# A change to a kernel

A Trainium2 kernel in raw Bass. Each change is traced through the code before it is run; then its result is given, and at the end why.

## The inputs

From the reference program:

~~~python
kernel_name = 'mk_prb_d1_jaxref_r8_73f4d4'
~~~

The reference program's inputs, by name, type and shape:

~~~text
L0_attn_hidden_states: float32 [32, 256, 128]
L0_attn_ln1_g: float32 [128]
L0_attn_ln1_b: float32 [128]
L0_attn_ln2_g: float32 [128]
L0_attn_ln2_b: float32 [128]
L0_attn_q_U: float32 [128, 16, 48]
L0_attn_q_V: float32 [16, 48, 8]
L0_attn_q_b: float32 [16, 8]
L0_attn_k_U: float32 [128, 16, 48]
L0_attn_k_V: float32 [16, 48, 8]
L0_attn_k_b: float32 [16, 8]
L0_attn_v_U: float32 [128, 16, 48]
L0_attn_v_V: float32 [16, 48, 8]
L0_attn_v_b: float32 [16, 8]
L0_attn_out_U: float32 [128, 96]
L0_attn_out_V: float32 [96, 128]
L0_attn_out_b: float32 [128]
L0_attn_fc1_U: float32 [128, 64]
L0_attn_fc1_V: float32 [64, 512]
L0_attn_fc1_b: float32 [512]
L0_attn_fc2_U: float32 [512, 64]
L0_attn_fc2_V: float32 [64, 128]
L0_attn_fc2_b: float32 [128]
L0_ffn_Wr: float32 [128, 9]
L0_ffn_Wg: float32 [9, 128, 352]
L0_ffn_Wu: float32 [9, 128, 352]
L0_ffn_Wd: float32 [9, 352, 128]
~~~

## The kernel

This version passes the check below. Parts that the changes do not touch are left out, as marked.

~~~python
import math
from collections import namedtuple
from contextlib import ExitStack
import concourse.bass as bass
from concourse import mybir
F32 = mybir.dt.float32
F32R = mybir.dt.float32r
BF16 = mybir.dt.bfloat16
I32 = mybir.dt.int32
U32 = mybir.dt.uint32
ALU = mybir.AluOpType
ACT = mybir.ActivationFunctionType
# ... lines 13 to 17 left out
TPC = CHUNK // P
# ... lines 19 to 38 left out
    chunks = tokens // CHUNK
# ... lines 40 to 87 left out
    def two(self, name, shape, dtype=F32):
# ... lines 89 to 91 left out
    def sem(self, name):
        return self.stack.enter_context(self.nc.semaphore(f"{self.prefix}_{name}"))
    def two_sems(self, name):
        return [self.sem(f"{name}{k}") for k in range(2)]
def inverse_root(dve, step, x, y, bits, tmp):
    step(dve.tensor_scalar(bits, x.bitcast(I32), 1, None, ALU.arith_shift_right))
    step(dve.tensor_scalar(y.bitcast(I32), bits, -1.0, float(0x5F3759DF), ALU.mult, ALU.add))
    for _ in range(3):
        step(dve.tensor_tensor(tmp, y, y, ALU.mult))
        step(dve.scalar_tensor_tensor(out=tmp, in0=tmp, scalar=-0.5, in1=x, op0=ALU.mult, op1=ALU.mult))
        step(dve.scalar_tensor_tensor(out=y, in0=tmp, scalar=1.5, in1=y, op0=ALU.add, op1=ALU.mult))
def first_and_attention(nc, env):
    w = env["w"]
    tokens, tiles, chunks, slot_tiles, slots = env["tokens"], env["tiles"], env["chunks"], env["slot_tiles"], env["slots"]
# ... lines 106 to 117 left out
    with ExitStack() as stack:
# ... lines 119 to 165 left out
        x_all = home[:, 0:tiles * P].rearrange("p (n d) -> p n d", d=P)
# ... lines 167 to 175 left out
        earlier = after_x.take([tiles, EXPERTS], tiles)
# ... lines 177 to 179 left out
        count_f, run_tiles, end_a, end_b, base = (after_x.take([EXPERTS]) for _ in range(5))
        count_i = after_x.take([EXPERTS], P, I32)
        slot_f = after_x.take([tiles, 2])
        past = after_x.take([slot_tiles, EXPERTS], 1)
        expert_f, tile_no = (after_x.take([slot_tiles], 1) for _ in range(2))
        under_qk = Room(qk_parts[:].bitcast(F32))
        u_in = [under_qk.take([HEADS * RANK_QKV]) for _ in "qkv"]
        stats = under_qk.take([tiles, 6])
        under_k = Room(under_k_words[:])
        ut = [under_k.take([4 * P], PR) for _ in range(6)]
        under_ctx_t = Room(ctx_t[:])
        fc1_v, ut_fc2 = under_ctx_t.take([HID], RANK_MLP), under_ctx_t.take([HCH * P], RANK_MLP)
        under_xs = Room(xs[1][:].rearrange("p t k w -> p (t k w)"))
        raw_w1, raw_qkv, out_v = under_xs.take([HID]), under_xs.take([3, P]), under_xs.take([P], RANK_OUT)
        under_xn = Room(xn_both[:])
        v_in = [under_xn.take([PAIRS, 2 * DH], PR) for _ in "qkv"]
        ut_small = under_xn.take([2 * P])
        fc2_u, out_u = under_xn.take([HCH, RANK_MLP]), under_xn.take([RANK_OUT])
        under_h = Room(h[0][:])
        fc1_u, fc2_v = under_h.take([RANK_MLP]), under_h.take([P], RANK_MLP)
        under_ctx = Room(ctx[:].rearrange("p t d -> p (t d)"))
        b_rows, v_b = (under_ctx.take([P]) for _ in range(2))
        under_turned = Room(ctx_turned[:])
        w_router = under_turned.take([32])
        ln1_g, ln1_b, ln2_g, ln2_b, q_b, k_b, g_q = (under_turned.take([1]) for _ in range(7))
        fc1_b = under_turned.take([HCH])
        under_probs = Room(probs[:].rearrange("p n c -> p (n c)"))
        xn_made = [under_probs.take([TPC, P]) for _ in range(2)]
        xnr = [under_probs.take([TPC, P]) for _ in range(2)]
        xt_made = [under_probs.take([CHUNK]) for _ in range(2)]
        by_expert = [under_probs.take([P]) for _ in range(2)]
        mean, var, tmp, rstd, rstd2, std2, both_rstd = (under_probs.take([tiles]) for _ in range(7))
        root_bits = under_probs.take([tiles], P, I32)
        blank = xs[0][:].rearrange("p t k w -> p (t k) w")
        assert FILL == 2 * TPC
        def xt_of(c):
            return xt[c][:] if c < 2 else xt_made[c % 2]
        bank = [t_ps[0][:], t_ps[1][:], m_ps[0][:], m_ps[1][:], pv_ps[:, 0:CHUNK], pv_ps[:, CHUNK:2 * CHUNK], free_ps[0][:], free_ps[1][:]]
        turn_ps, score_ps = bank[4:6], bank[0:2]
        XL = 4
        x_loaded = [s.sem(f"x_loaded{k}") for k in range(XL)]
        mats_loaded, vectors_loaded, biases_loaded = s.sem("mats_loaded"), s.sem("vectors_loaded"), s.sem("biases_loaded")
        qkv_loaded, experts_loaded = s.sem("qkv_loaded"), s.sem("experts_loaded")
        router_cleared, router_loaded = s.sem("router_cleared"), s.sem("router_loaded")
        zero_filled, spare_ready = s.sem("zero_filled"), s.sem("spare_ready")
# ... lines 225 to 231 stand in the diff
        logits_ready, logits_copied = s.sem("logits_ready"), s.sem("logits_copied")
        route, gap_ready, gap_exped = (s.sem(n) for n in ("route", "gap_ready", "gap_exped"))
        tile_counted, count_copied, counted = (s.sem(n) for n in ("tile_counted", "count_copied", "counted"))
        half_copied, slots_ready, routed_all = (s.sem(n) for n in ("half_copied", "slots_ready", "routed_all"))
        const_ready, cleared, ones_ready = s.sem("const_ready"), s.sem("cleared"), s.sem("ones_ready")
        v_cleared, other_cleared = s.sem("v_cleared"), s.sem("other_cleared")
        xt_loaded, xn_loaded, xs_loaded = s.two_sems("xt_loaded"), s.two_sems("xn_loaded"), s.two_sems("xs_loaded")
        q_done, k_done, v_done = s.sem("q_done"), s.sem("k_done"), s.sem("v_done")
        q_hi_ready, k_hi_ready = s.sem("q_hi_ready"), s.sem("k_hi_ready")
        q_split, k_split, v_ready = s.sem("q_split"), s.sem("k_split"), s.sem("v_ready")
        stack_free, k_stack_free, k_stack_started = s.sem("stack_free"), s.sem("k_stack_free"), s.sem("k_stack_started")
        q_stacked, k_stacked = ([s.two_sems(f"{n}_stacked_seq{b}_") for b in range(2)] for n in "qk")
        max_started = s.sem("max_started")
        max_scores, max_taken = s.sem("max_scores"), s.sem("max_taken")
        max_turned, max_copied = s.sem("max_turned"), s.sem("max_copied")
        max_stacked = s.two_sems("max_stacked")
        scores_done, exp_done = s.sem("scores_done"), s.sem("exp_done")
        pv_done, ctx_copied = s.sem("pv_done"), s.sem("ctx_copied")
        ctx_back, inv_ready, ctx_ready = s.sem("ctx_back"), s.sem("inv_ready"), s.sem("ctx_ready")
        ctx_again, ctx_turned_ready = s.sem("ctx_again"), s.sem("ctx_turned_ready")
        out_done, h_done, h_stored = s.sem("out_done"), s.sem("h_done"), s.two_sems("h_stored")
        x_out_ready, slot_ready = s.sem("x_out_ready"), s.sem("slot_ready")
        rows_ready, w_hi_ready = s.sem("rows_ready"), s.sem("w_hi_ready")
        scatter_started, scattered = s.sem("scatter_started"), s.two_sems("scattered")
        N_MATS, N_VECTORS, N_QKV = 6, 4 + 2 * LANES + 2, 3 + 6
        N_FIRST = 4 + EXPERTS + 1
        FILLS = slots // (FILL * P)
        assert slots % (FILL * P) == 0
        FILLS_LATE = 2 * TPC
        W_PARTS = 2 + len(FF_CHUNKS)
        W_FROM = 3
        N_FOLD_ACT, N_FOLD_PE = 21, 11
        MAX_FROM = 8
        EARLY = 2 * UNITS - MAX_FROM
        MAX_SLOTS = {(MAX_FROM + m) % (2 * UNITS): [(int(m < EARLY), m)] for m in range(2 * UNITS)}
        SPLIT_SLOTS = range(2, 2 + 2 * EXPERTS, 2)
        HALVES = 2 * UNITS // 2
        STACK_AT = 5
        assert UNITS // TPC * STACK_AT >= UNITS
        Q_AT, K_AT, V_AT = (3, 7), (4, 8), 6
        MAX_AT = 9
        LOOP_MAX = chunks - MAX_AT
# ... lines 274 to 276 left out
        with nc.Block() as block:
            @block.sync
            def _(sp):
                n = tiles // XL
                for k in range(XL):
                    sp.dma_start(x_all[:, k * n:(k + 1) * n, :], env["x_tiles"][:, k * n:(k + 1) * n, :]).then_inc(x_loaded[k], 16)
# ... lines 283 to 296 left out
                def store_xn(c):
                    sp.wait_ge(xn_ready, c + 1)
# ... lines 299 to 397 left out
                for b in range(2):
                    store_h(at(chunks // 2 - 1, 1), b)
                    sp.wait_ge(h_stored[b], 16 * (chunks + 1))
                sp.wait_ge(biases_loaded, 32)
                sp.wait_ge(experts_loaded, 16 * W_PARTS * EXPERTS)
            @block.gpsimd
            def _(pool):
                for k in range(3):
                    pool.memset(v_in[k], 0.0).then_inc(diag_cleared, 1)
                pool.memset(w_router, 0.0).then_inc(router_cleared, 1)
                pool.memset(ident[:], 0.0).then_inc(first_ready, 1)
                pool.memset(ones, 1.0).then_inc(first_ready, 1)
                pool.wait_ge(first_ready, 2)
                pool.affine_select(out=ident[:], in_=ident[:], compare_op=ALU.not_equal, fill=1.0, base=0,
                                   pattern=[[-1, P]], channel_multiplier=1).then_inc(first_ready, 1)
                pool.affine_select(out=earlier_of, in_=ones, compare_op=ALU.is_ge, fill=0.0, base=-1,
                                   pattern=[[1, P]], channel_multiplier=-1).then_inc(first_ready, 1)
                pool.memset(blank, 0.0).then_inc(spare_ready, 1)
                pool.memset(q_stack[0].bitcast(F32), 0.0).then_inc(cleared, 1)
                pool.wait_ge(spare_ready, 1)
                pool.iota(blank[:, :, ROW_AT].bitcast(I32), pattern=[[1, FILL]], base=2 * tokens, channel_multiplier=FILL).then_inc(spare_ready, 1)
                pool.memset(mask_st[:], 0.0).then_inc(const_ready, 1)
                pool.memset(mask_ts[:], 0.0).then_inc(const_ready, 1)
                pool.wait_ge(first_ready, 4)
                pool.tensor_copy(ident_b[:], ident[:]).then_inc(const_ready, 1)
                pool.wait_ge(const_ready, 2)
                pool.affine_select(out=mask_st[:], in_=mask_st[:], compare_op=ALU.is_ge, fill=MASKED, base=P,
                                   pattern=[[-1, SEQ]], channel_multiplier=1).then_inc(const_ready, 1)
                pool.affine_select(out=mask_ts[:], in_=mask_ts[:], compare_op=ALU.is_ge, fill=MASKED, base=0,
                                   pattern=[[0, LANES], [1, P]], channel_multiplier=-1).then_inc(const_ready, 1)
                pool.memset(v_ones[0][:], 1.0).then_inc(v_cleared, 1)
                def fill(k):
                    pool.dma_start(env["slot_x"][k * FILL * P:(k + 1) * FILL * P, :].rearrange("(p n) d -> p (n d)", p=P),
                                   blank.rearrange("p n d -> p (n d)")).then_inc(zero_filled, 16)
                pool.wait_ge(spare_ready, 2)
                pool.wait_ge(x_loaded[XL - 1], 16)
                for k in range(FILLS - FILLS_LATE):
                    fill(k)
                pool.memset(q_stack[1].bitcast(F32), 0.0).then_inc(other_cleared, 1)
                def stack_k(c, b):
                    pool.wait_ge(k_split, c.index + 1)
                    pool.sem_inc(k_stack_started, 1)
                    cols = slice(b * SEQ, (b + 1) * SEQ)
# ... lines 441 to 453 stand in the diff
                    if c == 4:
                        pool.iota(tile_no_i, pattern=[[1, slot_tiles]], base=0, channel_multiplier=0).then_inc(first_ready, 1)
                        pool.iota(row_of[:], pattern=[[2 * P, tiles], [1, 2]], base=0, channel_multiplier=2).then_inc(rows_ready, 1)
                    if c == K_AT[0] + 4:
                        stack_k(at(0, 0), 0)
                    if c == K_AT[0] + 5:
# ... lines 460 to 466 stand in the diff
                pool.wait_ge(ones_ready, 2)
                pool.memset(v_ones[1][:], 1.0).then_inc(v_cleared, 1)
                def add_bias(p):
                    pool.wait_ge(xn_loaded[p.parity], 16 * (p.turn + 1))
                    pool.sem_inc(scatter_started, 1)
                    pool.tensor_tensor(xn[p.parity], xn[p.parity], out_bias[:].unsqueeze(1).to_broadcast([P, TPC, P]), ALU.add).then_inc(x_out_ready, 1)
                def number_rows(c):
                    if c.index >= 2:
                        pool.wait_ge(scattered[c.parity], 16 * 2 * TPC * c.turn)
                    pool.sem_inc(scatter_started, 1)
                    pool.tensor_copy(slot_now[c.parity][:], slot_of[:, ds(c.index * 2 * TPC, 2 * TPC)]).then_inc(slot_ready, 1)
                    pool.tensor_copy(xs[c.parity][:, :, :, ROW_AT].bitcast(I32),
                                     row_of[:, ds(c.index * 2 * TPC, 2 * TPC)].rearrange("p (t k) -> p t k", k=2)).then_inc(slot_ready, 1)
                    pool.wait_ge(xs_loaded[c.parity], 32 * (c.turn + 1))
                    pool.wait_ge(slot_ready, 2 * (c.index + 1))
                    pool.sem_inc(scatter_started, 1)
                def scatter(c, col):
                    t, k = divmod(col, 2)
                    pool.indirect_dma_start(env["slot_x"][:], bass.IndirectOffsetOnAxis(ap=slot_now[c.parity][:, col:col + 1], axis=0),
                                            xs[c.parity][:, t, k, :], None).then_inc(scattered[c.parity], 16)
                def after_scores(p, slot):
                    pool.wait_ge(scores_done, 2 * UNITS * p.index + slot)
                    pool.sem_inc(scatter_started, 1)
                def step(half, d):
                    p = at(half, d)
                    first, last = p.index == 0, p.index == last_chunk
                    two_ahead = p.index < last_chunk - 1
                    if not last:
                        if not first:
                            pool.wait_ge(scores_done, 2 * UNITS * p.index)
                            pool.sem_inc(k_stack_free, 1)
                        stack_k(at(half, d + 1), 1)
                    add_bias(p)
                    if first:
                        for k in range(FILLS_LATE):
                            if k > 0:
                                after_scores(p, UNITS // TPC * k // 2)
                            fill(FILLS - FILLS_LATE + k)
                        after_scores(p, UNITS // TPC * STACK_AT)
                        stack_k(at(half, d + 2), 0)
                        return
                    if p.index == 1:
                        pool.wait_ge(slots_ready, 1)
# ... lines 510 to 522 left out
                pool.wait_ge(rows_ready, 1)
# ... lines 524 to 529 left out
                step(chunks // 2 - 1, 0)
                step(chunks // 2 - 1, 1)
                for k in range(2):
                    pool.wait_ge(scattered[k], 16 * 2 * TPC * (chunks // 2))
            @block.scalar
            def _(act):
                act.wait_ge(x_loaded[0], 16)
                for k, n in enumerate("qkv"):
                    act.dma_start(u_in[k], w[f"{n}_U"].rearrange("d h r -> d (h r)")).then_inc(qkv_loaded, 16)
                act.wait_ge(diag_cleared, 3)
                for k, n in enumerate("qkv"):
                    by_pair = w[f"{n}_V"].rearrange("(j two) r e -> two r j e", two=2)
                    for b in range(2):
                        act.dma_start(v_in[k][b * RANK_QKV:(b + 1) * RANK_QKV, :, b * DH:(b + 1) * DH],
                                      by_pair[b]).then_inc(qkv_loaded, 16)
                act.wait_ge(router_cleared, 1)
                act.dma_start(w_router[:, 0:EXPERTS], w["Wr"]).then_inc(router_loaded, 16)
                for dst, name in ((ln1_g, "ln1_g"), (ln1_b, "ln1_b"), (ln2_g, "ln2_g"), (ln2_b, "ln2_b")):
                    act.dma_start(dst, w[name].rearrange("(p o) -> p o", o=1), allow_slow_non_contiguous=True).then_inc(vectors_loaded, 16)
                for r in range(6):
                    act.wait_ge(fold_pe, r + 1)
                    act.copy(ut[r], bank[r][0:PR, :]).then_inc(fold_act, 1)
                act.wait_ge(fold_pe, 7)
                for k in range(2):
                    act.copy(raw_qkv[:, k, :].rearrange("p (i e g) -> p g i e", i=LANES, e=DH),
                             bank[6][:, k * P:(k + 1) * P].rearrange("p (g i e) -> p g i e", i=LANES, e=DH)).then_inc(fold_act, 1)
                act.copy(raw_qkv[:, 2, :], bank[6][:, 2 * P:3 * P]).then_inc(fold_act, 1)
                act.wait_ge(fold_pe, 8)
                act.copy(ut_small[0:RANK_OUT, 0:P], bank[7][0:RANK_OUT, 0:P]).then_inc(fold_act, 1)
                act.copy(ut_small[0:RANK_MLP, P:2 * P], bank[7][0:RANK_MLP, P:2 * P]).then_inc(fold_act, 1)
                act.wait_ge(fold_pe, 9)
                act.copy(ut_fc2, bank[0][0:RANK_MLP, :]).then_inc(fold_act, 1)
                act.wait_ge(vectors_loaded, 16 * N_VECTORS)
                act.mul(g_q, ln1_g, float(DH) ** -0.5).then_inc(fold_act, 1)
                act.wait_ge(fold_pe, 10)
                act.copy(wo[:], bank[1][:, 0:P]).then_inc(fold_act, 1)
                act.copy(raw_w1, bank[2]).then_inc(fold_act, 1)
                act.copy(w2[:].rearrange("p c d -> p (c d)"), bank[3]).then_inc(fold_act, 1)
                act.wait_ge(fold_act, 16)
                act.activation(wq[:], raw_qkv[:, 0, :], ACT.Identity, scale=g_q).then_inc(fold_act, 1)
                act.activation(wk[:], raw_qkv[:, 1, :], ACT.Identity, scale=ln1_g).then_inc(fold_act, 1)
                act.activation(wv[:], raw_qkv[:, 2, :], ACT.Identity, scale=ln1_g).then_inc(fold_act, 1)
                act.activation(w1[:], raw_w1, ACT.Identity, scale=ln2_g).then_inc(fold_act, 1)
# ... lines 573 to 579 stand in the diff
                def copy_xt(c):
                    act.wait_ge(xt_turned, c + 1)
                    if c >= 4:
                        act.wait_ge(xt_stored[c % 2], 16 * (c // 2 - 1))
                    act.copy(xt_of(c), turn_ps[c % 2]).then_inc(xt_ready, 1)
                def copy_by_expert(c):
                    act.wait_ge(routed_t, c + 1)
                    if c >= 2:
                        act.wait_ge(logits_ready, c - 1)
                    act.copy(by_expert[c % 2], score_ps[c % 2][:, 0:P]).then_inc(by_expert_ready, 1)
                def high_q(c, bank):
                    act.wait_ge(q_done, c.index + 1)
                    if c.index >= 2:
                        for b in range(2):
                            act.wait_ge(q_stacked[b][c.parity], 16 * Q_STACKS * c.turn)
                    act.activation(q_hi[c.parity], free_ps[bank][:], ACT.Identity, bias=q_bias[:]).then_inc(q_hi_ready, 1)
                def high_k(c, bank):
                    act.wait_ge(k_done, c.index + 1)
                    if c.index >= 1:
                        prev = (1 - c.parity, c.turn if c.parity else c.turn - 1)
                        for b in range(2):
                            act.wait_ge(k_stacked[b][prev[0]], 16 * K_STACKS * (prev[1] + 1))
                    act.activation(k_hi, free_ps[bank][:], ACT.Identity, bias=k_bias[:]).then_inc(k_hi_ready, 1)
                act.wait_ge(xn_ready, 1)
                normalise_again(0)
                act.wait_ge(xn_ready, 2)
                normalise_again(1)
                copy_xt(0)
                for c in range(chunks):
                    if c + 2 < chunks:
                        act.wait_ge(xn_ready, c + 3)
                        normalise_again(c + 2)
                    for k in range(2):
                        if c == Q_AT[k] + 1:
                            act.wait_ge(bias_ready, 4)
                            high_q(at(0, k), 1 - k)
                        if c == K_AT[k] + 1:
                            high_k(at(0, k), k)
                    if c + 1 < chunks:
                        copy_xt(c + 1)
                    copy_by_expert(c)
                def copy_max(c, b, bank):
                    act.wait_ge(max_turned, 2 * c.index + b + 1)
# ... lines 623 to 631 left out
                    act.wait_ge(pv_done, HALVES // 2 * seq + GROUPS + 1 + k)
                    if k == 0 and not (isinstance(seq, int) and seq == 0):
                        act.wait_ge(ctx_back, 2 * seq)
                    act.copy(ctx_t[:, k * CHUNK:(k + 1) * CHUNK], pv_ps[:, k * CHUNK:(k + 1) * CHUNK]).then_inc(ctx_copied, 1)
                def copy_turned(seq, bank):
                    act.wait_ge(ctx_again, seq + 1)
                    if not (isinstance(seq, int) and seq == 0):
                        act.wait_ge(out_done, seq)
                    act.copy(ctx_turned[:], free_ps[bank][:, 0:SEQ]).then_inc(ctx_turned_ready, 1)
                def step(half, d):
                    p, far = at(half, d), at(half, d + 2)
                    x = p.index
                    first = isinstance(x, int) and x == 0
                    two_left = isinstance(x, int) and x >= last_chunk - 1
                    for slot in range(2 * UNITS):
                        exp_unit(p, slot)
                        if isinstance(x, int) and x == last_chunk and slot in SPLIT_SLOTS:
                            e = SPLIT_SLOTS.index(slot)
                            act.copy(w_hi[:, e, :], w_gate_up[:, e, :].bitcast(F32)).then_inc(w_hi_ready, 1)
                        if slot == 4 and first:
                            act.wait_ge(gap_ready, 1)
                            act.activation(gap_exp, gap, ACT.Exp).then_inc(gap_exped, 1)
                        if x == last_chunk and slot == 1:
                            act.wait_ge(experts_loaded, 16 * W_PARTS * EXPERTS)
                        if slot == 1 and not first:
                            copy_context(2 * x - 1, 1)
                        if slot == 8 and not first:
                            copy_turned(2 * x - 1, bank_of(3, d))
                        if slot == 9:
                            copy_max(p, 1, bank_of(4, d))
                        if slot == 11:
                            copy_context(2 * x, 0)
                        if slot == 12 and not two_left:
                            high_q(far, bank_of(6, d))
                        if slot == 13:
                            copy_context(2 * x, 1)
                        if slot == 14 and not two_left:
                            high_k(far, bank_of(7, d))
                        if slot == 20:
                            copy_turned(2 * x, bank_of(10, d))
                        if slot == 21 and not (isinstance(x, int) and x == last_chunk):
                            copy_max(at(half, d + 1), 0, bank_of(11, d))
                        if slot == 23:
# ... lines 675 to 681 stand in the diff
                step(0, 0)
                for half in range(0, chunks // 2 - 2):
                    step(half, 1)
                    step(half, 2)
                step(chunks // 2 - 2, 1)
                step(chunks // 2 - 1, 0)
                step(chunks // 2 - 1, 1)
                copy_context(2 * chunks - 1, 1)
                copy_turned(2 * chunks - 1, bank_of(3, 2))
            @block.tensor
            def _(pe):
                pe.wait_ge(first_ready, 4)
                pe.wait_ge(qkv_loaded, 16 * N_QKV)
                for r in range(6):
                    for j in range(4):
                        pair = 4 * (r % 2) + j
                        last = pe.transpose(bank[r][0:PR, j * P:(j + 1) * P], u_in[r // 2][:, pair * PR:(pair + 1) * PR], ident[:])
                    last.then_inc(fold_pe, 1)
                for r in range(6):
                    pe.wait_ge(fold_act, r + 1)
                    for j in range(4):
                        pair = 4 * (r % 2) + j
                        col = (r // 2) * P + pair * 2 * DH
                        last = pe.matmul(bank[6][:, col:col + 2 * DH], ut[r][:, j * P:(j + 1) * P],
                                         v_in[r // 2][:, pair, :], start=True, stop=True)
                last.then_inc(fold_pe, 1)
                pe.wait_ge(mats_loaded, 16 * N_MATS)
                pe.transpose(bank[7][0:RANK_OUT, 0:P], out_u, ident[:])
                pe.transpose(bank[7][0:RANK_MLP, P:2 * P], fc1_u, ident[:]).then_inc(fold_pe, 1)
                for c in range(HCH):
                    last = pe.transpose(bank[0][0:RANK_MLP, c * P:(c + 1) * P], fc2_u[:, c, :], ident[:])
                last.then_inc(fold_pe, 1)
                pe.wait_ge(fold_act, 12)
                pe.matmul(bank[1][:, 0:P], ut_small[0:RANK_OUT, 0:P], out_v, start=True, stop=True)
                pe.matmul(bank[2], ut_small[0:RANK_MLP, P:2 * P], fc1_v, start=True, stop=True)
                for c in range(HCH):
                    last = pe.matmul(bank[3][:, c * P:(c + 1) * P], ut_fc2[:, c * P:(c + 1) * P], fc2_v, start=True, stop=True)
                last.then_inc(fold_pe, 1)
                pe.wait_ge(fold_act, N_FOLD_ACT)
                pe.matmul(bank[6][:, 0:1], raw_qkv[:, 0, :], ln1_b, start=True, stop=True)
                pe.matmul(bank[6][:, 1:2], raw_qkv[:, 1, :], ln1_b, start=True, stop=True)
                for c in range(HCH):
                    pe.matmul(bank[6][:, 2 + c:3 + c], raw_w1[:, c * P:(c + 1) * P], ln2_b, start=True, stop=True)
# ... lines 725 to 731 stand in the diff
                        last = pe.transpose(turn_ps[c % 2][:, t * P:(t + 1) * P], xnr[c % 2][:, t, :], ident[:])
                    last.then_inc(xt_turned, 1)
                def score(c):
                    pe.wait_ge(xt_ready, c + 1)
                    if c >= 2:
                        pe.wait_ge(logits_copied, c - 1)
                    for t in range(TPC):
                        last = pe.matmul(score_ps[c % 2][32 * t:32 * t + 32, 0:P], w_router, xt_of(c)[:, t * P:(t + 1) * P], start=True, stop=True,
                                         skip_group_check=True)
                    last.then_inc(routed_t, 1)
                def score_back(c):
                    pe.wait_ge(by_expert_ready, c + 1)
                    pe.transpose(score_ps[c % 2][:, P:2 * P], by_expert[c % 2], ident[:]).then_inc(logits_ready, 1)
                def count_tiles(bank):
                    pe.wait_ge(gap_ready, 1)
                    for e in range(EXPERTS):
                        last = pe.matmul(free_ps[bank][0:tiles, e:e + 1], chosen[:, :, e], ones[:, 0:1], start=True, stop=True)
                    last.then_inc(tile_counted, 1)
                def count_all(bank):
                    pe.wait_ge(count_copied, 1)
                    pe.matmul(free_ps[bank][:, EXPERTS:2 * EXPERTS], ones[0:tiles, :], tile_count, start=True, stop=True)
                def count_half(bank, k):
                    part, to = slice(k * half_cols, (k + 1) * half_cols), slice(CHUNK - half_cols, CHUNK)
                    if k == 0:
                        pe.wait_ge(count_copied, 2)
                    else:
                        pe.wait_ge(half_copied, 1)
                    pe.matmul(free_ps[bank][:, to], earlier_of, chosen.rearrange("p t e -> p (t e)")[:, part], start=True, stop=False)
                    pe.matmul(free_ps[bank][:, to], ones[0:tiles, :], earlier.rearrange("k t e -> k (t e)")[:, part],
                              start=False, stop=True).then_inc(counted, 1)
                def project_q(c, bank, free, n):
                    if c.index < 2:
                        pe.wait_ge(xt_ready, c.index + 1)
                    else:
                        pe.wait_ge(xt_loaded[c.parity], 16 * c.turn)
                    pe.wait_ge(free, n) if n is not None else None
                    pe.matmul(free_ps[bank][:], wq[:], xt[c.parity][:], start=True, stop=True).then_inc(q_done, 1)
                def project_k(c, bank, free, n):
                    pe.wait_ge(free, n) if n is not None else None
                    pe.matmul(free_ps[bank][:], wk[:], xt[c.parity][:], start=True, stop=True).then_inc(k_done, 1)
                def project_v(c, bank, free, n):
                    pe.wait_ge(free, n)
                    for t in range(TPC):
# ... lines 775 to 964 left out
            def _(dve):
                n = tiles // XL
                for k in range(XL):
                    dve.wait_ge(x_loaded[k], 16)
                    for t in range(k * n, (k + 1) * n):
                        dve.bn_stats(stats[:, t, :], x_all[:, t, :]).then_inc(stats_done, 1)
# ... lines 971 to 976 left out
                step(dve.tensor_tensor(mean, stats[:, :, 1], stats[:, :, 4], ALU.add))
                step(dve.tensor_tensor(tmp, stats[:, :, 1], stats[:, :, 4], ALU.subtract))
                step(dve.tensor_tensor(var, stats[:, :, 2], stats[:, :, 5], ALU.add))
                step(dve.tensor_tensor(tmp, tmp, tmp, ALU.mult))
                step(dve.tensor_scalar(var, var, 1.0 / P, None, ALU.mult))
                step(dve.scalar_tensor_tensor(out=var, in0=tmp, scalar=0.25, in1=var, op0=ALU.mult, op1=ALU.add))
                step(dve.tensor_scalar(mean, mean, 0.5, None, ALU.mult))
                step(dve.tensor_scalar(std2, var, 1.0, None, ALU.mult))
                step(dve.tensor_scalar(var, var, LN_EPS, None, ALU.add))
                inverse_root(dve, step, var, rstd, root_bits, tmp)
                step(dve.tensor_tensor(var, rstd, rstd, ALU.mult))
                step(dve.tensor_tensor(var, var, std2, ALU.mult))
                step(dve.tensor_scalar(var, var, LN_EPS, None, ALU.add))
                inverse_root(dve, step, var, rstd2, root_bits, tmp)
                step(dve.tensor_tensor(both_rstd, rstd, rstd2, ALU.mult))
                dve.sem_inc(ln_ready, 1)
                step(dve.tensor_tensor(std2, var, rstd2, ALU.mult))
                def normalise_x(c):
                    if c >= 2:
                        dve.wait_ge(xn_stored[c % 2], 16 * (c // 2))
                        dve.wait_ge(xnr_act, c - 1)
                    for t in range(TPC):
                        tile = c * TPC + t
                        last = dve.tensor_scalar(xn_made[c % 2][:, t, :], x_all[:, tile, :], mean[:, tile:tile + 1], rstd[:, tile:tile + 1],
                                                 ALU.subtract, ALU.mult)
                    last.then_inc(xn_ready, 1)
                def copy_logits(c):
                    dve.wait_ge(logits_ready, c + 1)
                    dve.tensor_tensor(logits[:, c * TPC:(c + 1) * TPC, :], score_ps[c % 2][:, P:2 * P].rearrange("p (t e) -> p t e", e=32)[:, :, 0:EXPERTS],
                                      std2[:, c * TPC:(c + 1) * TPC].unsqueeze(2).to_broadcast([P, TPC, EXPERTS]), ALU.mult).then_inc(logits_copied, 1)
                def add_biases():
                    dve.wait_ge(fold_pe, N_FOLD_PE)
                    dve.wait_ge(vectors_loaded, 16 * N_VECTORS)
                    dve.tensor_scalar(q_bias[:], bank[6][:, 0:1], q_b, float(DH) ** -0.5, ALU.add, ALU.mult).then_inc(bias_ready, 1)
                    dve.tensor_tensor(k_bias[:], bank[6][:, 1:2], k_b, ALU.add).then_inc(bias_ready, 1)
                    dve.tensor_tensor(mlp_bias[:], bank[6][:, 2:2 + HCH], fc1_b, ALU.add).then_inc(bias_ready, 1)
                    dve.tensor_tensor(v_bias[:], bank[6][:, P:2 * P], v_b, ALU.add).then_inc(bias_ready, 1)
                def over_experts(a):
                    return a.unsqueeze(2).to_broadcast([P, tiles, EXPERTS])
                def routing_links():
                    routed = [0]
                    def link(ins):
                        routed[0] += 1
                        ins.then_inc(route, 1)
# ... lines 1021 to 1027 stand in the diff
                        link(dve.tensor_reduce(top[k], rest, AX.X, ALU.max))
                        yield
                        linked()
                        link(dve.tensor_tensor(work, rest, over_experts(top[k]), ALU.is_equal))
                        yield
                        linked()
                        link(dve.tensor_tensor(work, work, rev_e, ALU.mult))
                        yield
                        linked()
                        link(dve.tensor_reduce(key, work, AX.X, ALU.max))
                        yield
                        linked()
                        link(dve.tensor_tensor(pick[k], rev_e, over_experts(key), ALU.is_equal))
                        yield
                        linked()
                        if k == 0:
                            link(dve.scalar_tensor_tensor(out=left, in0=pick[0], scalar=LOWEST, in1=logits, op0=ALU.mult, op1=ALU.add))
                            yield
                            linked()
                    link(dve.tensor_tensor(chosen, pick[0], pick[1], ALU.add))
                    dve.tensor_tensor(gap, top[1], top[0], ALU.subtract).then_inc(gap_ready, 1)
                    yield
                    dve.wait_ge(tile_counted, 1)
                    dve.tensor_copy(tile_count, free_ps[1][0:tiles, 0:EXPERTS]).then_inc(count_copied, 1)
                    yield
                    dve.wait_ge(count_copied, 1)
                    dve.tensor_tensor(earlier, tile_count.unsqueeze(1).to_broadcast([tiles, tiles, EXPERTS]),
                                      earlier_of[0:tiles, 0:tiles].unsqueeze(2).to_broadcast([tiles, tiles, EXPERTS]), ALU.mult).then_inc(count_copied, 1)
                    yield
                    dve.wait_ge(gap_exped, 1)
                    linked()
                    link(dve.tensor_scalar(gap_sum, gap_exp, 1.0, None, ALU.add))
                    link(dve.tensor_copy(tile_no, tile_no_i))
                    yield
                    linked()
                    link(dve.reciprocal(mix[:, :, 0], gap_sum))
                    yield
                    dve.wait_ge(counted, 1)
                    link(dve.tensor_scalar(count_f, free_ps[1][:, EXPERTS:2 * EXPERTS], float(P - 1), None, ALU.add))
                    dve.tensor_copy(work[:, 0:tiles // 2, :], free_ps[1][:, CHUNK - half_cols:].rearrange("p (t e) -> p t e", e=EXPERTS)).then_inc(half_copied, 1)
                    yield
                    linked()
                    link(dve.tensor_copy(count_i, count_f))
                    link(dve.tensor_tensor(mix[:, :, 1], mix[:, :, 0], gap_exp, ALU.mult))
# ... lines 1072 to 1088 left out
                    link(dve.tensor_tensor(base, e_src, run_tiles, ALU.subtract))
                    yield
                    linked()
                    link(dve.tensor_scalar(base, base, float(P), None, ALU.mult))
# ... lines 1093 to 1098 left out
                    for k in range(2):
                        link(dve.tensor_tensor(pick[k], pick[k], work, ALU.mult))
# ... lines 1101 to 1124 left out
                def low_q(c, bank):
                    dve.wait_ge(q_hi_ready, c.index + 1)
                    dve.scalar_tensor_tensor(out=q_lo[c.parity], in0=free_ps[bank][:], scalar=q_bias[:], in1=q_hi[c.parity].bitcast(F32),
                                             op0=ALU.add, op1=ALU.subtract).then_inc(q_split, 1)
                def low_k(c, bank):
                    dve.wait_ge(k_hi_ready, c.index + 1)
                    dve.scalar_tensor_tensor(out=k_lo, in0=free_ps[bank][:], scalar=k_bias[:], in1=k_hi.bitcast(F32),
                                             op0=ALU.add, op1=ALU.subtract).then_inc(k_split, 1)
# ... lines 1133 to 1150 left out
                def normalise(seq, t, bank):
# ... lines 1152 to 1158 left out
                    dve.tensor_tensor(ctx[:, t, :].rearrange("p (h e) -> p h e", e=DH), rows[:, :, 0:DH],
                                      ctx_inv[:, t, :].unsqueeze(2).to_broadcast([P, HEADS, DH]), ALU.mult).then_inc(ctx_ready, 1)
# ... lines 1161 to 1168 left out
                def step(half, d):
# ... lines 1170 to 1175 left out
                    for slot in range(2 * UNITS):
# ... lines 1177 to 1194 left out
                        if last and slot - 1 in SPLIT_SLOTS:
                            e = SPLIT_SLOTS.index(slot - 1)
                            dve.wait_ge(w_hi_ready, e + 1)
                            dve.tensor_tensor(w_gate_up[:, e, :], w_gate_up[:, e, :].bitcast(F32), w_hi[:, e, :].bitcast(F32), ALU.subtract)
# ... lines 1199 to 1240 left out
def experts_and_mlp(nc, env):
# ... lines 1242 to 1248 left out
    chunks, tiles = env["chunks"], env["tiles"]
# ... lines 1250 to 1252 left out
    with ExitStack() as stack:
# ... lines 1254 to 1273 left out
        mean, var, tmp, rstd = (s.sb(n, [P, tiles]) for n in ("mean", "var", "tmp", "rstd"))
# ... lines 1275 to 1306 left out
        with nc.Block() as block:
# ... lines 1308 to 1347 left out
            def _(pool):
# ... lines 1349 to 1369 left out
                pool.tensor_tensor(w1_lo[:], w1[:], w1_hi[:].bitcast(F32), ALU.subtract).then_inc(w1_split, 1)
# ... lines 1371 to 1563 left out
            def _(dve):
                def low_x(c, early=False):
# ... lines 1566 to 1568 left out
                    dve.tensor_tensor(x_lo[c.parity][:], x_ps[c.parity][:, 0:P], x_hi[c.parity][:].bitcast(F32), ALU.subtract).then_inc(x_split, 1)
                def gated(c, early=False):
# ... lines 1571 to 1573 left out
                    dve.tensor_tensor(hidden[c.parity][:], gate[c.parity][:], up_ps[c.parity][:, 0:FF], ALU.mult).then_inc(hidden_done, 1)
# ... lines 1575 to 1579 left out
                def ln2_links():
# ... lines 1581 to 1583 left out
                    dve.tensor_tensor(mean[:], parts[:, :, 1], parts[:, :, 4], ALU.add).then_inc(ln_step, 1)
                    dve.tensor_tensor(tmp[:], parts[:, :, 1], parts[:, :, 4], ALU.subtract).then_inc(ln_step, 1)
# ... lines 1586 to 1588 left out
                    dve.tensor_tensor(tmp[:], tmp[:], tmp[:], ALU.mult).then_inc(ln_step, 1)
                    dve.tensor_scalar(var[:], var[:], 1.0 / P, LN_EPS, ALU.mult, ALU.add).then_inc(ln_step, 1)
                    dve.tensor_scalar(mean[:], mean[:], 0.5, None, ALU.mult).then_inc(ln_step, 1)
                    yield
                    dve.wait_ge(ln_step, 6)
                    dve.scalar_tensor_tensor(out=var[:], in0=tmp[:], scalar=0.25, in1=var[:], op0=ALU.mult, op1=ALU.add).then_inc(ln_step, 1)
# ... lines 1595 to 1599 left out
                    dve.tensor_scalar(y.bitcast(I32), bits, -1.0, float(0x5F3759DF), ALU.mult, ALU.add).then_inc(ln_step, 1)
                    done = 9
                    for _ in range(3):
                        yield
                        dve.wait_ge(ln_step, done)
                        dve.tensor_tensor(tmp[:], y, y, ALU.mult).then_inc(ln_step, 1)
                        yield
                        dve.wait_ge(ln_step, done + 1)
                        dve.scalar_tensor_tensor(out=tmp[:], in0=tmp[:], scalar=-0.5, in1=var[:], op0=ALU.mult, op1=ALU.mult).then_inc(ln_step, 1)
                        yield
                        dve.wait_ge(ln_step, done + 2)
                        dve.scalar_tensor_tensor(out=y, in0=tmp[:], scalar=1.5, in1=y, op0=ALU.add, op1=ALU.mult).then_inc(ln_step, 1)
# ... lines 1612 to 1615 left out
                def normalise(c, early=False):
# ... lines 1617 to 1619 left out
                    for t in range(TPC):
                        tile = c.index * TPC + t
                        last = dve.tensor_scalar(hn[c.parity][:, t, :], h[c.parity][:, t, :], mean[:, ds(tile, 1)], rstd[:, ds(tile, 1)],
                                                 ALU.subtract, ALU.mult)
                    last.then_inc(hn_ready, 1)
                def low(c, early=False):
# ... lines 1626 to 1628 left out
                    dve.tensor_tensor(hn_lo[c.parity][:], t_ps[c.parity][:], hn_hi[c.parity][:].bitcast(F32), ALU.subtract).then_inc(hn_split, 1)
                def add_up(quad, d):
# ... lines 1631 to 1643 left out
                    for k in range(2):
                        for t in range(TPC):
                            last = dve.scalar_tensor_tensor(out=sums[:, t, :], in0=rows[d % AHEAD][:, 2 * t + k, :], scalar=mix_cols[:, ds(c.index * 2 * TPC + 2 * t + k, 1)],
                                                            in1=sums[:, t, :], op0=ALU.mult, op1=ALU.add)
# ... lines 1648 to 1708 left out
~~~

## The check

Each version is built for the chip and then run in the instruction-level simulator with its race detector on. The run must end, and the outputs must be finite and agree with the reference within bounds. A version can fail by a data race, a semaphore race, a deadlock, NaN or inf, wrong values, a read of memory that it has not written, or a refusal by the build. The simulator fills memory that was never written with NaN and refuses most reads of bytes that still belong to an earlier tile. The race detector takes semaphore waits and drains, with what follows from them, as order. Queue order serves between TensorE's matmuls and transposes, except in the row-tile case below; on another engine it does not order a compute instruction's write after an earlier compute instruction's read, whatever the distance. It also counts as data races, when nothing orders them, two engines on one PSUM bank and 32-partition quadrant, reads included; two matmuls from different row tiles of one tiling mode into one bank and quadrant; and two Pool instructions in which different Q7 cores both read or both write the same 16 partitions, the cores being counted from each operand's start partition. A wait on an engine's compute instruction covers its earlier compute instructions. Most reads of SBUF or PSUM bytes last written under another tensor's name are refused, padding included.

## Change 1, to the kernel above

~~~diff
--- before.py
+++ after.py
@@ -225,7 +225,7 @@
         first_ready, diag_cleared = s.sem("first_ready"), s.sem("diag_cleared")
         fold_pe, fold_act, bias_ready = s.sem("fold_pe"), s.sem("fold_act"), s.sem("bias_ready")
         stats_done, ln_step, ln_ready = s.sem("stats_done"), s.sem("ln_step"), s.sem("ln_ready")
-        xn_ready, xnr_act, xnr_pool = s.sem("xn_ready"), s.sem("xnr_act"), s.sem("xnr_pool")
+        xn_ready, xnr_act = s.sem("xn_ready"), s.sem("xnr_act")
         xt_turned, xt_ready = s.sem("xt_turned"), s.sem("xt_ready")
         xn_stored, xt_stored = s.two_sems("xn_stored"), s.two_sems("xt_stored")
         routed_t, by_expert_ready = s.sem("routed_t"), s.sem("by_expert_ready")
@@ -441,13 +441,9 @@
                     for part, k in enumerate((k_hi, k_lo, k_hi)):
                         pool.dma_start(k_stack[c.parity][32 * part:32 * part + 32, :, cols].bitcast(F32),
                                        k[:, cols].bitcast(F32)).then_inc(k_stacked[b][c.parity], 16)
-                pool.wait_ge(ln_ready, 1)
                 for c in range(chunks):
                     if c >= 2:
                         pool.wait_ge(xt_turned, c - 1)
-                    tile = c * TPC + TPC - 1
-                    pool.tensor_scalar(xnr[c % 2][:, TPC - 1, :], x_all[:, tile, :], mean[:, tile:tile + 1], both_rstd[:, tile:tile + 1],
-                                       ALU.subtract, ALU.mult).then_inc(xnr_pool, 1)
                     if c == 3:
                         for e in range(EXPERTS):
                             pool.memset(rev_e[:, :, e], float(EXPERTS - e)).then_inc(first_ready, 1)
@@ -460,7 +456,7 @@
                         stack_k(at(0, 0), 1)
                     if c == K_AT[1] + 4:
                         stack_k(at(0, 1), 0)
-                pool.wait_ge(xnr_pool, chunks)
+                pool.wait_ge(rows_ready, 1)
                 pool.memset(k_stack[0][ROWS:ROWS + 1].bitcast(F32), 1.0).then_inc(ones_ready, 1)
                 pool.wait_ge(ones_ready, 1)
                 pool.memset(k_stack[1][ROWS:ROWS + 1].bitcast(F32), 1.0).then_inc(ones_ready, 1)
@@ -573,7 +569,7 @@
                 act.wait_ge(first_ready, 4)
                 act.activation(b_rows, ones, ACT.Identity, scale=ln1_b).then_inc(fold_act, 1)
                 def normalise_again(c):
-                    for t in range(TPC - 1):
+                    for t in range(TPC):
                         tile = c * TPC + t
                         last = act.activation(xnr[c % 2][:, t, :], xn_made[c % 2][:, t, :], ACT.Identity, scale=rstd2[:, tile:tile + 1])
                     last.then_inc(xnr_act, 1)
@@ -675,7 +671,6 @@
                             copy_context(2 * x + 1, 0)
                 copy_max(at(0, 0), 0, 0)
                 act.wait_ge(logits_copied, chunks)
-                act.wait_ge(xnr_pool, chunks)
                 for k in range(2):
                     act.wait_ge(xn_stored[k], 16 * chunks // 2)
                     act.wait_ge(xt_stored[k], 16 * (chunks // 2 - 1))
@@ -725,7 +720,6 @@
                 pe.matmul(bank[6][:, P:2 * P], b_rows, raw_qkv[:, 2, :], start=True, stop=True).then_inc(fold_pe, 1)
                 def turn(c):
                     pe.wait_ge(xnr_act, c + 1)
-                    pe.wait_ge(xnr_pool, c + 1)
                     if c >= 2:
                         pe.wait_ge(xt_ready, c - 1)
                     for t in range(TPC):
@@ -1021,7 +1015,7 @@
                     def linked():
                         dve.wait_ge(route, routed[0])
                     dve.wait_ge(logits_copied, chunks)
-                    dve.wait_ge(xnr_pool, chunks)
+                    dve.wait_ge(xnr_act, chunks)
                     dve.wait_ge(xn_ready, chunks)
                     dve.wait_ge(first_ready, N_FIRST)
                     for k, rest in enumerate((logits, left)):
~~~

### Trace

**Step 1. The hunks in order.**
- H1: semaphore `xnr_pool` is no longer made.
- H2: Pool loses `wait_ge(ln_ready, 1)` and the per-chunk `tensor_scalar`, which wrote `xnr[c % 2][:, TPC-1, :]` from `x_all`, `mean` and `both_rstd` and incremented `xnr_pool`.
- H3: before the `k_stack[0][ROWS:ROWS+1]` memset, Pool waits `rows_ready >= 1` instead of `xnr_pool >= chunks`.
- H4: `normalise_again` covers `range(TPC)`, so ACT also writes the last tile of `xnr`.
- H5: ACT drops its `xnr_pool` wait before the main phase.
- H6: PE `turn(c)` drops its `xnr_pool` wait.
- H7: DVE routing waits `xnr_act >= chunks` instead of `xnr_pool >= chunks`.

**Step 2. Value of the moved tile.** Pool computed `(x - mean) * both_rstd`, and `both_rstd` is `rstd * rstd2`. ACT now computes `Identity(rstd2 * xn_made)`, where `xn_made` is `(x - mean) * rstd`. These agree up to fp32 rounding. Does DVE fill the last tile of `xn_made`? `normalise_x` runs `for t in range(TPC)`, so tile index `c * TPC + TPC - 1` is written. The `scale=rstd2[:, tile:tile+1]` operand is a [P, 1] pointer in SBUF, the form already used for the other tiles. The column lies inside `take([tiles])`. The value is right.

**Step 3. Read after write on ACT.** Is `rstd2` complete before ACT reads it? ACT waits `xn_ready` at 1, 2, then `c + 3`. The increment sits on the last `tensor_scalar` of `normalise_x(c)`, and a wait on it covers DVE's earlier instructions, the second `inverse_root` included. Chunk 0 needs 1, chunk 1 needs 2, and chunk `chunks-1` is normalised at loop index `chunks-3` with `xn_ready >= chunks`. All producers are covered.

**Step 4. Reuse of `xn_made`.** At c=2, DVE overwrites `xn_made[0]` after `xn_stored[0] >= 16` and `xnr_act >= 1`. The increment of `xnr_act` is on `last`, which is now t = TPC-1, so the new read is inside what it covers. At the final chunk the wait is `xnr_act >= chunks-2`, meaning chunk `chunks-3`, the previous user of that buffer. Had the increment stayed on an earlier tile this would race, but `last.then_inc` follows the loop.

**Step 5. Reuse of `xnr`.** Pool used `xt_turned >= c-1` before writing at c. What orders ACT's write of chunk c+2 against PE's read in `turn(c)`? For c=0, `normalise_again(2)` comes after `copy_xt(0)`, which waited `xt_turned >= 1`. For c=1, iteration 0 ran `copy_xt(1)`, which waited `xt_turned >= 2`, before `normalise_again(3)`. For a middle c=5, iteration 4 ran `copy_xt(5)` with `xt_turned >= 6`. The last write, chunk `chunks-1`, follows `copy_xt(chunks-3)`. Every slot is read before it is overwritten, and the wait covers all tiles.

**Step 6. PE `turn`.** `pe.wait_ge(xnr_act, c + 1)` now covers all the tiles, TPC-1 included. Did the dropped wait also order PE after Pool's earlier work? `ident` is closed by `pe.wait_ge(first_ready, 4)`. `ident_b`, the masks, `q_stack` and `v_ones` have `const_ready`, `cleared`, `other_cleared` and `v_cleared`. Their waits stand in left-out lines, so whether each reader waits by itself is not shown. This is a residual risk.

**Step 7. Pool after the removed `ln_ready` wait.** Which Pool writes relied on it? Rev_e memsets occur at c=3 after `xt_turned >= 2`, which follows `xnr_act` and so `xn_ready` and all layer-norm statistics. The iotas at c=4 need `xt_turned >= 3`. The stacking at 7 and 8 waits `k_split`. Nothing of substance is issued at c=0 or 1 any more. `ln_ready` still receives an increment, with no printed waiter left, which harms nothing.

**Step 8. Pool core overlap at the `k_stack` memset.** The memset starts at partition `ROWS` and covers one partition, so its core, counted from the start partition, can differ from that of full-height Pool writes. The Trainium skill's GPSIMD page says consecutive Pool instructions are not a barrier between Q7 cores. So does `rows_ready >= 1` cover all earlier Pool compute? In queue order: rev_e memsets (c=3), `tile_no_i` iota, then `row_of` iota with `rows_ready` (c=4). After that only waits, `sem_inc` and `dma_start` in `stack_k` remain. The `row_of` iota is the last compute instruction, and a wait on it covers the previous ones. Then `ones_ready` 1 and 2 separate the two memsets and `v_ones[1]`. The replaced wait is sufficient because the per-chunk `tensor_scalar` is gone.

**Step 9. Can `rows_ready` hang or be ambiguous?** It is incremented once, at c=4. `K_AT` and the trips at 7 and 8 require more chunks than that. The loop is unrolled Python, so the iota precedes the wait. A later `rows_ready` wait is at the same value. No hang and no second increment is printed.

**Step 10. `first_ready` increments.** Waits at 4 sit on PE and ACT, and the increments 5 and up follow `xt_turned >= 2`, which needs PE and ACT past those waits. DVE needs `N_FIRST = 4 + EXPERTS + 1`, exactly the total. Its coverage of `rev_e` and `tile_no_i` does not depend on `xnr_pool`.

**Step 11. H7 on DVE.** Routing already waits `logits_copied >= chunks`, itself downstream of all turns. `xnr_act` reaches exactly `chunks`, one per call, at ACT loop index `chunks-3` at the latest. ACT does not need routing for that. If `after_x` reuses `x_all`, its readers are now only `bn_stats` and `normalise_x`, and `xn_ready >= chunks` covers both. The layout line is left out.

**Step 12. H5: `probs` over `xnr`, `xn_made` and `rstd2`.** ACT's `exp_unit` writes after ACT's own reads, and queue order does not serve. The last `normalise_again(chunks-1)` increments `xnr_act`; PE `turn(chunks-1)` waits it and increments `xt_turned`; ACT's `copy_xt(chunks-1)` waits `xt_turned >= chunks`. That chain orders the reads. PE's reads are in it too, DVE's are under `logits_copied >= chunks`, and the stores under `xn_stored`. Pool no longer touches `mean` or `both_rstd`.

**Step 13. Names.** Every printed use of `xnr_pool` is removed. Left-out lines are stated as untouched and would have had to change otherwise.

**Step 14. Weighing.** No printed line shows a fault. The riskiest new access is ACT's write of the last `xnr` tile, closed by `act.wait_ge(xt_turned, c + 1)` in `copy_xt`; next is the partition-`ROWS` memset, closed by `rows_ready` on the last Pool compute instruction. The remaining doubt is an ordering that some unseen line took only through `xnr_pool`. The forecast is a pass.

Verdict before the run: it passes the check (chance of passing: 88 in 100).

### Result

The version passed the check. It also gave the right result on a Trainium2 chip.

## Why change 1 passed

A near version failed with a data race:

~~~text
RaceCondition: Serialization hazard (Pool instruction with Q7 core 6 writing SBUF partitions 96-111 then Pool instruction with Q7 core 0 writing SBUF partitions 96-111): the earlier instruction is Pool instruction #43 and engine Pool is only synchronized with Pool instructions through #22 when the current instruction issues; two Q7 cores both reading, or both writing, the same 16 SBUF partitions at the same time can corrupt data and hang the Pool engine (seen on trn2 hardware). Make the Pool engine wait for the earlier instruction's completion before it issues the current one.
Earlier instruction:
[cut]
~~~

From that version to this one:

~~~diff
--- before.py
+++ after.py
@@ -457,4 +457,5 @@
                     if c == K_AT[1] + 4:
                         stack_k(at(0, 1), 0)
+                pool.wait_ge(rows_ready, 1)
                 pool.memset(k_stack[0][ROWS:ROWS + 1].bitcast(F32), 1.0).then_inc(ones_ready, 1)
                 pool.wait_ge(ones_ready, 1)
~~~

The risk lies in Pool's first memset after the chunk loop, `pool.memset(k_stack[0][ROWS:ROWS + 1].bitcast(F32), 1.0)`. Cores are counted from the operand's start partition (a settled fact that the message also shows), so this one-partition write runs on core 0, while a full-height Pool write reaches partitions 96-111 with core 6. The message states the deciding rule: two Q7 cores both writing the same 16 partitions need a wait for the earlier instruction's completion. The Trainium skill's GPSIMD page agrees that consecutive Pool instructions are no barrier between cores.

The old wait on `xnr_pool` went with Pool's `tensor_scalar`. Its replacement is `pool.wait_ge(rows_ready, 1)`. That semaphore is incremented by the `row_of` iota at `c == 4`, Pool's last compute instruction before the memset; only waits, `sem_inc` and `dma_start` follow it. Under the check's rule the wait covers Pool's earlier compute instructions too.

The near version lacks just that line. Its message has core 6, then core 0, writing 96-111, with Pool synchronized only through #22 and the earlier write at #43. That pair is likely the `row_of` iota, or one close before it, and this memset; the cut message does not name them.

For the tile moved to ACT, `xt_turned` in `copy_xt` orders PE's reads before each reuse of `xnr`.

The trace in hindsight. The forecast was right. Step 8 decided it: it found the start-partition core count and showed that `rows_ready` sits on the last Pool compute instruction before the memset. The near version's message confirms that this wait is needed.

Step 7 is false in "The stacking at 7 and 8", and step 9 in "the trips at 7 and 8": `K_AT` is `(4, 8)`, so `stack_k` is called at c = 8, 9 and 12. Neither conclusion changes, since all three come after the iota at c = 4.

Step 6 rested on left-out waits and step 11 on a left-out layout line. The pass settles both doubts for the check, and the chip run gave the right result.

To carry over. When a Pool instruction and its semaphore are removed, find the next Pool write whose operand starts at another partition, and check that a wait still covers the last earlier Pool compute instruction that touches those partitions.
